# A change to a kernel

A Trainium2 kernel in raw Bass. Each change is traced through the code before it is run; then its result is given, and at the end why.

## The inputs

From the reference program:

~~~python
kernel_name = 'mk_adaln_ffn_d1_seqx_r4_3c47a5'
_drawn_inputs = setup_inputs
def setup_inputs(seed: int=0):
    np.random.seed(seed)
    _w = jnp.asarray
    def _rec_inputs():
        import jax
        import jax.numpy as jnp
        _rk = jax.random.key(seed)
        x = -7.109e-05 + 0.9999 * jax.random.normal(jax.random.fold_in(_rk, 1), (64, 64, 1024), jnp.float32)
        _lenS = 64 - jax.random.randint(jax.random.fold_in(_rk, 7), (64,), 0, max(1, 64 // 4) + 1, jnp.int32)
        _lenS2 = 64 - jax.random.randint(jax.random.fold_in(_rk, 8), (64,), 0, max(1, 64 // 4) + 1, jnp.int32)
        itok_B_0_15 = jax.random.randint(jax.random.fold_in(_rk, 11), (64,), 0, 16, jnp.int32)
        return (x, itok_B_0_15)
    x, itok_B_0_15 = _rec_inputs()
    def _L0_cond_setup():
        import jax, jax.numpy as jnp
        import numpy as np
        NUM_CONDITIONS = 16
        IN_CH = 64
        OUT_CH = 64
        B = 64
        T = 1024
        key = jax.random.key(seed)
        k_x, k_w, k_c = jax.random.split(key, 3)
        x = jax.random.normal(k_x, (B, IN_CH, T), dtype=jnp.float32)
        bound = float(np.sqrt(6.0 / IN_CH))
        weights = jax.random.uniform(k_w, (NUM_CONDITIONS, IN_CH, OUT_CH), dtype=jnp.float32, minval=-bound, maxval=bound)
        condition = jax.random.randint(k_c, (B,), 0, NUM_CONDITIONS, dtype=jnp.int64)
        return {'x': x, 'weights': weights, 'condition': condition}
    _L0_cond_all = _L0_cond_setup()
    _L0_cond_in = {k: v for k, v in _L0_cond_all.items() if k in ('weights',)}
    del _L0_cond_all
    def _L0_ffn_setup():
        import jax, jax.numpy as jnp
        import numpy as np
        import math
        B, S, IN, OUT = (4, 512, 1024, 1024)
        E, R, K = (8, 64, 128)
        SCALE = 64.0 / 64.0
        MULTIPLIER = 1.0
        key = jax.random.key(seed)
        ks = jax.random.split(key, 6)
        return {'x': jax.random.normal(ks[0], (B, S, IN), jnp.float32), 'W_org': jax.random.normal(ks[1], (OUT, IN), jnp.float32) * 0.02, 'lora_down': jax.random.normal(ks[2], (E, IN, R), jnp.float32) * 0.02, 'lora_up': jax.random.normal(ks[3], (E, R, OUT), jnp.float32) * 0.02, 'lora_keys': jax.random.normal(ks[4], (E, K), jnp.float32), 'Wq': jax.random.normal(ks[5], (K, IN), jnp.float32) * 0.02}
    _L0_ffn_all = _L0_ffn_setup()
    _L0_ffn_in = {k: v for k, v in _L0_ffn_all.items() if k in ('W_org', 'lora_down', 'lora_up', 'lora_keys', 'Wq')}
    del _L0_ffn_all
    return {'x': x, 'itok_B_0_15': itok_B_0_15, 'L0_cond_weights': _L0_cond_in['weights'], 'L0_ffn_W_org': _L0_ffn_in['W_org'], 'L0_ffn_lora_down': _L0_ffn_in['lora_down'], 'L0_ffn_lora_up': _L0_ffn_in['lora_up'], 'L0_ffn_lora_keys': _L0_ffn_in['lora_keys'], 'L0_ffn_Wq': _L0_ffn_in['Wq']}
def setup_inputs(seed=0):
    import zlib
    import numpy as np
    out = dict(_drawn_inputs(seed))
    spreads = {}
    factors = {'L0_ffn_lora_keys': 8.0, 'L0_ffn_Wq': 8.0}
    for name, (base, spread) in spreads.items():
        noise = np.random.default_rng([zlib.crc32(name.encode()), seed]).standard_normal(out[name].shape)
        drawn = base * np.exp(spread * noise) if base else spread * noise
        out[name] = jnp.asarray(drawn.astype(out[name].dtype))
    for name, factor in factors.items():
        out[name] = (out[name] * factor).astype(out[name].dtype)
    return out
~~~

## The kernel

This version passes the check below. Parts that the changes do not touch are left out, as marked.

~~~python
from contextlib import ExitStack
import concourse.bass as bass
from concourse import mybir
P = 128
F32 = mybir.dt.float32
F32R = mybir.dt.float32r
I32 = mybir.dt.int32
ALU = mybir.AluOpType
ACT = mybir.ActivationFunctionType
AX = mybir.AxisListType
PASSES = ((0, 0), (1, 0), (0, 1))
P1, P2, P6, P7, P5, P3, P4 = range(7)
# ... lines 13 to 24 left out
):
    B, C, IN = x.shape
    NCOND = cond_w.shape[0]
    OUT = w_org.shape[0]
    E, _, R = lora_down.shape
    K = wq.shape[0]
    ER = E * R
    BT = P // C
    T = B // BT
    NQ = T // 4
    NP = T // 2
    KC = IN // P
    EC = ER // P
    OC = OUT // P
    N = 512
    BQ = 4 * BT
    DP = 4
# ... lines 42 to 47 left out
    down_v = lora_down.rearrange("(n a) (k p) r -> n p (a k) r", n=DP, k=KC)
# ... lines 49 to 53 left out
    with ExitStack() as ctx:
# ... lines 55 to 58 left out
        def sem(name):
            return ctx.enter_context(nc.semaphore(name))
        tu = [at(f"tu_{s}", 28672 * n, [P, NS, 2, N], F32R) for n, s in enumerate("hl")]
        down = [at(f"down_{s}", 57344 + 16384 * n, [P, KC, ER], F32R) for n, s in enumerate("hl")]
        yq = [at(f"yq_{s}", 90112 + 16384 * n, [P, KC, N], F32R) for n, s in enumerate("hl")]
        y_full = at("y_full", 122880, [P, 8, 4, P])
# ... lines 65 to 69 left out
        wq_raw = at("wq_raw", 172032, [P, IN])
# ... lines 71 to 94 left out
        ident = small("ident", [P, P])
        ones_r = small("ones_r", [P, P], F32R)
        gate = small("gate", [P, E, KC])
        keys_sb = small("keys_sb", [E, K])
        keys_t = small("keys_t", [K, E])
# ... lines 100 to 113 left out
        h_ps = psum("h_ps", [P, 2, N])
        x_ps = psum("x_ps", [P, 2, N])
        w_ps = psum("w_ps", [P, 2, N])
        keys_ps = h_ps[:, 0, 0:E]
        gate_ps = h_ps[:, 1, 128:128 + KC * E].rearrange("p (k e) -> p k e", e=E)
        scores = h_ps[:, 1, 0:2 * BQ * E]
        cond_loaded = sem("cond_loaded")
        keys_loaded = sem("keys_loaded")
        x_loaded = [sem(f"x_loaded_{i}") for i in range(4)]
        cw_loaded = [sem(f"cw_loaded_{i}") for i in range(4)]
        down_loaded = [sem(f"down_loaded_{n}") for n in range(DP)]
        wq_loaded = sem("wq_loaded")
        up_loaded = [sem(f"up_loaded_{n}") for n in range(EC)]
# ... lines 127 to 135 left out
        keys_turned = sem("keys_turned")
        keys_ready = sem("keys_ready")
        gate_done = sem("gate_done")
        gate_ready = sem("gate_ready")
        down_hi = sem("down_hi")
        down_lo = [sem(f"down_lo_{n}") for n in range(DP)]
# ... lines 142 to 144 left out
        tu_lo_pool = sem("tu_lo_pool")
        y_done = sem("y_done")
# ... lines 147 to 155 stand in the diff
        z_lo = sem("z_lo")
        scores_done = sem("scores_done")
        scores_ready = sem("scores_ready")
# ... lines 159 to 164 left out
        h_done = sem("h_done")
        g_ready = sem("g_ready")
# ... lines 167 to 172 left out
        r4_ready = sem("r4_ready")
        c11_ready = sem("c11_ready")
        c12_ready = sem("c12_ready")
# ... lines 176 to 200 left out
        def raw_piece(n):
            return down_raw[n][:, :].rearrange("p (a k r) -> p a k r", a=EP, k=KC)
# ... lines 203 to 232 left out
        def _(sp):
            def load_x(t):
                i = t % 4
                if t >= 4:
                    sp.wait_ge(y_done, 2 * (t - 3))
                sp.dma_start(x_sb[:, i, :], x_v[t, :, :]).then_inc(x_loaded[i], 16)
            def load_cw(t):
                i = t % 4
                if t >= 4:
                    sp.wait_ge(cw_ready, t - 3)
# ... lines 243 to 248 stand in the diff
                t, r = n // 2, n % 2
                sp.wait_ge(*copied(n))
                sp.dma_start(y_dram[t // 2, :, 4 * r:4 * r + 4, t % 2, :],
                             y_full[:, n % 8, :, :]).then_inc(y_stored[n % 8], 16)
            def store_r(j, b, ready):
                sp.wait_ge(ready, j + 1)
                sp.dma_start(r_dram[j, :, b, :], blk[j % 2][:, b, :]).then_inc(r_stored[j % 2], 16)
            def load_org(c):
                if c < 4:
                    sp.wait_ge(y_done, 2 * (T - 3 + c))
                else:
                    sp.wait_ge(org_turned, 2 * (c - 3))
                sp.dma_start(x_sb[:, c % 4, :], org_v[c]).then_inc(org_loaded[c % 4], 16)
            def load_yb(p):
                for n in range(4 * p, 4 * p + 4):
                    sp.wait_ge(y_stored[n % 8], 16 * (n // 8 + 1))
# ... lines 265 to 271 left out
            def load_xb(p, h):
                sp.dma_start(blkx[:, h, :, :].rearrange("p n s -> p (n s)"), x_rows[p, h]).then_inc(xb_loaded[h], 16)
            def store_out(p, b, added):
                sp.wait_ge(x_added, 4 * p + added)
                h, n = b // 2, b % 2
                sp.dma_start(out_rows[p, h][:, n * N:(n + 1) * N], blk[p % 3][:, b, :]).then_inc(out_stored[p % 3], 16)
            load_x(0)
            load_x(1)
            sp.wait_ge(cond_loaded, 16)
            sp.wait_ge(first_steps, 1)
            load_cw(0)
# ... lines 283 to 303 stand in the diff
                load_cw(t)
                load_x(t)
            for q in range(NQ):
                j0, j1 = 2 * q, 2 * q + 1
# ... lines 308 to 323 left out
                if q == NQ - 1:
                    for s in (P1, P2, P4):
                        sp.wait_ge(ga_hi[s], NP - 1)
                        sp.wait_ge(ga_lo[s], NP - 1)
                    for s in range(4):
                        sp.wait_ge(s_ready[s], NP - 1)
# ... lines 330 to 346 left out
            for p in range(NP):
                store_out(p, 0, 1)
                store_out(p, 3, 2)
                if p + 2 < NP:
                    if p == 0:
                        sp.wait_ge(tb_hi, 7)
                        sp.wait_ge(tb_lo, 7)
                    else:
                        sp.wait_ge(out_stored[(p - 1) % 3], 64 * ((p - 1) // 3 + 1))
                    load_r(p + 2)
                    for n in (P1, P2, P4):
                        sp.wait_ge(ba_hi[n], p + 1)
                        sp.wait_ge(ba_lo[n], p + 1)
                    for n in range(4):
                        sp.wait_ge(bs_ready[n], p + 1)
# ... lines 362 to 367 left out
                    load_xb(p + 1, 1)
            for i in range(3):
# ... lines 370 to 381 stand in the diff
                if t >= 3:
                    pool.wait_ge(y_done, 2 * (t - 2))
                pool.tensor_copy(cws[:, t % 3, :, :, :],
                                 cw_sb[:, i, :, :].rearrange("p b (d h) -> p b h d", h=2)).then_inc(cw_ready, 1)
            def split_up(n, hi):
                pool.wait_ge(tu_hi, hi)
                pool.tensor_tensor(tu[1][:, n, :, :], TU[n], tu[0][:, n, :, :], ALU.subtract).then_inc(tu_lo_pool, 1)
            def split_down(n):
                pool.wait_ge(down_loaded[n], 16)
                pool.wait_ge(down_hi, n + 1)
                pool.tensor_tensor(down_piece(1, n), raw_piece(n), down_piece(0, n),
                                   ALU.subtract).then_inc(down_lo[n], 1)
# ... lines 394 to 400 left out
            pool.memset(ident[:, :], 0.0).then_inc(first_steps, 1)
            pool.memset(ones_r[:, :].bitcast(F32), 1.0).then_inc(first_steps, 1)
            pool.wait_ge(first_steps, 2)
            pool.affine_select(out=ident[:, :], in_=ident[:, :], compare_op=ALU.not_equal, fill=1.0,
                               base=0, pattern=[[-1, P]], channel_multiplier=1).then_inc(first_steps, 1)
# ... lines 406 to 432 stand in the diff
                add_x(p, 1, o12_ready)
# ... lines 434 to 441 stand in the diff
                for b in range(BT):
                    which = act.value_load(cond_sb[0:1, BT * t + b:BT * t + b + 1], min_val=0, max_val=NCOND - 1)
                    act.dma_start(cw_sb[b * C:(b + 1) * C, t % 4, b, :], cond_w[which, :, :]).then_inc(cw_loaded[t % 4], 16)
            def copy_y(n):
# ... lines 446 to 453 stand in the diff
                t, r = n // 2, n % 2
# ... lines 455 to 462 stand in the diff
            def split_z(q):
                act.wait_ge(z_ready, q + 1)
                copy(zs[:, 0, :], z[:, :], z_hi)
            def exps(q):
                act.wait_ge(sdiff_ready, q + 1)
                nc.scalar.activation(sexp[:, :, :], sdiff[:, :, :], ACT.Exp,
                                     scale=1.0 / (C * float(K) ** 0.5)).then_inc(sexp_ready, 1)
            def hi_block(j, n, h, c):
                act.wait_ge(g_ready, EC * (j // 2) + 2 * c + 2)
                if j == 0 and n == P1:
                    act.wait_ge(down_lo[2], 1)
                    act.wait_ge(down_lo[3], 1)
# ... lines 475 to 477 left out
            def hi_sum(j, n, s):
                act.wait_ge(s_ready[s], j + 1)
                if j >= 1:
                    act.wait_ge(up_done[n], j)
                copy(g_slot(0, n), g_sum(s), ga_hi[n])
            def take_r(j, b, after, ready):
                act.wait_ge(up_done[after], j + 1)
                if j < 2:
                    act.wait_ge(tu_hi, 6 + j)
                    act.wait_ge(tu_lo, 4 + j)
                else:
                    act.wait_ge(r_stored[j % 2], 64 * (j // 2))
                copy(blk[j % 2][:, b, :], x_ps[:, j % 2, :], ready)
            def split_up(n, value):
                act.wait_ge(tu_sum, value)
                copy(tu[0][:, n, :, :], TU[n], tu_hi)
            def split_org(n):
                copy(tb[0][n][:, :, :], TBF[n], tb_hi)
# ... lines 496 to 503 stand in the diff
                if c < 4:
                    copy(org_f[0][0][:, :, c * P:(c + 1) * P], y_ps[:, 0, :].rearrange("p (k n) -> p k n", k=4), org_a)
                else:
                    act.wait_ge(org_turned, 2 * c + 2)
                    copy(org_f[1][1][:, :, (c - 4) * P:(c - 3) * P],
# ... lines 509 to 514 left out
            def b_hi_sum(p, n, s):
# ... lines 516 to 518 left out
                copy(b_slot(0, n), b_sum(s), ba_hi[n])
            act.dma_start(cond_sb[:, :], cond_v).then_inc(cond_loaded, 16)
            act.dma_start(keys_sb[:, :], lora_keys).then_inc(keys_loaded, 16)
            act.wait_ge(cond_loaded, 16)
# ... lines 523 to 554 stand in the diff
                else:
                    take_org(0)
                if q == 0:
                    for m in range(EC):
# ... lines 559 to 564 stand in the diff
                else:
                    take_org(1)
                hi_block(j0, P1, 0, 0)
                hi_sum(j0, P7, 2)
                if q == 0:
                    split_up(P3, 0)
                if more:
                    copy_y(n + 4)
                    copy_y(n + 5)
                else:
                    take_org(2)
# ... lines 576 to 584 stand in the diff
                hi_block(j0, P2, 0, 1)
                if more:
                    copy_y(n + 7)
# ... lines 588 to 638 stand in the diff
                take_r(j1, 3, P5, r4_ready)
                if more:
                    split_y(n + 7)
                else:
                    act.wait_ge(up_done[P7], NP)
                    b_hi_block(0, P1, 0, 0)
                take_r(j1, 1, P3, c12_ready)
            act.wait_ge(up_done[P4], NP)
# ... lines 647 to 670 left out
        def _(dve):
            def sub(dst, a, b, done):
                nc.vector.tensor_tensor(dst, a, b, ALU.subtract).then_inc(done, 1)
            def add(dst, a, b, done):
                nc.vector.tensor_tensor(dst, a, b, ALU.add).then_inc(done, 1)
            def copy_y(n):
                dve.wait_ge(y_done, n + 1)
                nc.vector.tensor_copy(y_full[:, n % 8, :, :],
                                      y_bank(n).rearrange("p (k n) -> p k n", k=4)).then_inc(y_copied_dve, 1)
# ... lines 680 to 693 stand in the diff
                sub(down_piece(1, n), raw_piece(n), down_piece(0, n), down_lo[n])
            def gate_sums(q):
                dve.wait_ge(y_summed, 8 * q + 8)
                nc.vector.tensor_tensor(yg[:, :, :, :],
                                        ysum[:, :, :].rearrange("p k b -> p b k").unsqueeze(2).to_broadcast([P, BQ, E, KC]),
                                        gate[:, :, :].unsqueeze(1).to_broadcast([P, BQ, E, KC]),
                                        ALU.mult).then_inc(yg_ready, 1)
                dve.wait_ge(yg_ready, q + 1)
                if q >= 1:
                    dve.wait_ge(z_hi, q)
                nc.vector.tensor_reduce(z[:, :].rearrange("p (b e) -> p b e", b=BQ), yg[:, :, :, :], AX.X,
                                        ALU.add).then_inc(z_ready, 1)
            def split_z(q):
                dve.wait_ge(z_ready, q + 1)
                dve.wait_ge(z_hi, q + 1)
                sub(zs[:, 1, :], z[:, :], zs[:, 0, :], z_lo)
            def softmax_first(q):
                dve.wait_ge(scores_done, q + 1)
                nc.vector.tensor_reduce(ssb[:, :, :].rearrange("p b e -> p (b e)"),
                                        scores.rearrange("p (h n) -> p n h", h=2), AX.X,
                                        ALU.add).then_inc(scores_ready, 1)
                dve.wait_ge(scores_ready, q + 1)
                nc.vector.tensor_reduce(smax[:, :], ssb[:, :, :], AX.X, ALU.max).then_inc(smax_ready, 1)
                dve.wait_ge(smax_ready, q + 1)
                nc.vector.tensor_tensor(sdiff[:, :, :], ssb[:, :, :],
                                        smax[:, :].unsqueeze(2).to_broadcast([P, BQ, E]),
                                        ALU.subtract).then_inc(sdiff_ready, 1)
            def softmax_last(q):
                dve.wait_ge(sexp_ready, q + 1)
                nc.vector.tensor_reduce(ssum[:, :], sexp[:, :, :], AX.X, ALU.add).then_inc(ssum_ready, 1)
                dve.wait_ge(ssum_ready, q + 1)
                nc.vector.reciprocal(srec[:, :], ssum[:, :]).then_inc(srec_ready, 1)
                dve.wait_ge(srec_ready, q + 1)
                for e in range(2):
                    rows64 = slice(e * R, (e + 1) * R)
                    nc.vector.tensor_tensor(coef[rows64, :, :],
                                            sexp[rows64, :, :].rearrange("p b (m e) -> p m b e", e=2)[:, :, :, e],
                                            srec[rows64, :].unsqueeze(1).to_broadcast([R, EC, BQ]),
                                            ALU.mult).then_inc(coef_ready, 1)
            def scale_h(q, m):
                dve.wait_ge(coef_ready, 2 * q + 2)
                dve.wait_ge(h_done, EC * q + m + 1)
                if q == 0 and m == 0:
                    dve.wait_ge(down_lo[0], 1)
                    dve.wait_ge(down_lo[1], 1)
                if q >= 1:
# ... lines 740 to 746 stand in the diff
            def sum_1(j):
                dve.wait_ge(g_ready, EC * (j // 2) + 4)
                if j >= 1:
                    dve.wait_ge(ga_hi[P5], j)
                    dve.wait_ge(ga_lo[P5], j)
# ... lines 752 to 759 left out
            def sum_3(j):
                dve.wait_ge(g_ready, EC * (j // 2) + 2)
                if j >= 1:
                    dve.wait_ge(ga_hi[P7], j)
                    dve.wait_ge(ga_lo[P7], j)
                sub(g_sum(2), g_block(j, 0, 0), g_block(j, 1, 0), s_ready[2])
            def sum_4(j):
                dve.wait_ge(s_ready[1], j + 1)
                if j >= 1:
                    dve.wait_ge(ga_hi[P3], j)
                    dve.wait_ge(ga_lo[P3], j)
                sub(g_sum(3), g_block(j, 0, 1), g_sum(1), s_ready[3])
            def lo_block(j, n, h, c):
                dve.wait_ge(ga_hi[n], j + 1)
                dve.wait_ge(g_ready, EC * (j // 2) + 2 * c + 2)
                sub(g_slot(1, n), g_block(j, h, c), g_slot(0, n), ga_lo[n])
            def lo_sum(j, n, s):
                dve.wait_ge(ga_hi[n], j + 1)
                dve.wait_ge(s_ready[s], j + 1)
                sub(g_slot(1, n), g_sum(s), g_slot(0, n), ga_lo[n])
            def end_c11(j):
                dve.wait_ge(up_done[P2], j + 1)
                dve.wait_ge(r1_ready, j + 1)
                add(blk[j % 2][:, 0, :], w_ps[:, 0, :], blk[j % 2][:, 0, :], c11_ready)
            def end_c22(j):
                dve.wait_ge(up_done[P7], j + 1)
                dve.wait_ge(r4_ready, j + 1)
                add(blk[j % 2][:, 3, :], w_ps[:, 1, :], blk[j % 2][:, 3, :], c22_ready)
            def end_c21(j):
                dve.wait_ge(up_done[P4], j + 1)
                dve.wait_ge(r2_ready, j + 1)
                add(blk[j % 2][:, 2, :], w_ps[:, 1, :], blk[j % 2][:, 2, :], c21_ready)
            def split_up(n, value):
                dve.wait_ge(tu_hi, value)
                sub(tu[1][:, n, :, :], TU[n], tu[0][:, n, :, :], tu_lo)
            def split_org(n, value):
                dve.wait_ge(tb_hi, value)
                sub(tb[1][n][:, :, :], TBF[n], tb[0][n][:, :, :], tb_lo)
# ... lines 798 to 804 stand in the diff
                                      y_ps[:, 1, :].rearrange("p (k n) -> p k n", k=4)).then_inc(org_b, 1)
            def sum_org(c):
                cols = slice((c - 4) * P, (c - 3) * P)
                dve.wait_ge(org_turned, 2 * c + 1)
                dve.wait_ge(tb_lo, 1)
                b12 = y_ps[:, 0, :].rearrange("p (k n) -> p k n", k=4)
                sub(org_f[0][0][:, :, cols], b12, org_f[0][0][:, :, cols], t1_part)
                dve.wait_ge(org_c, c - 3)
                sub(org_f[0][1][:, :, cols], org_f[1][1][:, :, cols], b12, t3_part)
            def b_sum_1(p):
                dve.wait_ge(yb_loaded[p % 2], 32 * (p // 2 + 1))
                if p >= 1:
                    dve.wait_ge(ba_hi[P5], p)
                    dve.wait_ge(ba_lo[P5], p)
# ... lines 819 to 833 left out
            def b_sum_4(p):
                dve.wait_ge(bs_ready[1], p + 1)
                if p >= 1:
                    dve.wait_ge(ba_hi[P3], p)
                    dve.wait_ge(ba_lo[P3], p)
# ... lines 839 to 855 left out
            def end_o22(p):
                dve.wait_ge(base_done[P7], p + 1)
                dve.wait_ge(b4_ready, p + 1)
                add(blk[p % 3][:, 3, :], w_ps[:, 1, :], blk[p % 3][:, 3, :], o22_ready)
            def end_o21(p):
# ... lines 861 to 916 stand in the diff
                else:
                    take_org(2)
                if q == 0:
# ... lines 920 to 925 stand in the diff
                sum_1(j0)
                sum_2(j0)
                lo_block(j0, P2, 0, 1)
# ... lines 929 to 938 stand in the diff
                    sub(U21, U21, U22, tu_sum)
# ... lines 940 to 984 stand in the diff
            end_c21(NP - 1)
            b_lo_block(0, P2, 0, 1)
            split_org(P3, 3)
# ... lines 988 to 1028 left out
        def _(pe):
            def make_y(n):
# ... lines 1031 to 1038 left out
                elif n >= 8:
                    pe.wait_ge(*copied(n - 2))
                for k in range(4):
                    col = (4 * r + k) * P
                    mm = nc.tensor.matmul(y_bank(n)[:, k * P:(k + 1) * P], x_sb[:, i, col:col + P],
# ... lines 1044 to 1074 stand in the diff
                pe.wait_ge(ga_hi[n], j + 1)
                pe.wait_ge(ga_lo[n], j + 1)
                if j == 0:
                    pe.wait_ge(tu_hi, built)
                    if n in (P2, P3):
# ... lines 1080 to 1082 left out
                for e in range(2):
                    for i, (s, w) in enumerate(PASSES):
                        mm = nc.tensor.matmul(bank, ga[s][:, n, e, :], tu[w][:, n, e, :],
                                              start=(first and e == 0 and i == 0), stop=(e == 1 and i == 2),
                                              skip_group_check=True)
                mm.then_inc(up_done[n], 1)
            def up_1(j):
                if j >= 2:
                    pe.wait_ge(c12_ready, j - 1)
# ... lines 1092 to 1112 left out
            def turn_org(c):
# ... lines 1114 to 1123 left out
                for a in range(2):
                    for k in range(4):
                        col = (4 * a + k) * P
                        mm = nc.tensor.transpose(y_ps[:, a, k * P:(k + 1) * P], x_sb[:, c % 4, col:col + P], ident[:, :])
                    mm.then_inc(org_turned, 1)
            def base_product(p, n, bank, first, built):
# ... lines 1130 to 1134 left out
                for k in range(4):
                    for i, (s, w) in enumerate(PASSES):
                        mm = nc.tensor.matmul(bank, ba[s][n][:, k, :], tb[w][n][:, k, :],
                                              start=(first and k == 0 and i == 0), stop=(k == 3 and i == 2),
                                              skip_group_check=True)
                mm.then_inc(base_done[n], 1)
            def base_1(p):
# ... lines 1142 to 1145 left out
                else:
                    pe.wait_ge(c12_ready, NP)
# ... lines 1148 to 1163 left out
            def base_5(p):
                pe.wait_ge(b2_ready, p + 1)
                base_product(p, P5, x_ps[:, p % 2, :], False, 6)
            def base_3(p):
                pe.wait_ge(b4_ready, p + 1)
                base_product(p, P3, x_ps[:, p % 2, :], False, 3)
            def base_4(p):
# ... lines 1171 to 1200 stand in the diff
                    turn_org(4)
                up_6(j0)
                up_7(j0)
                if not more:
                    turn_org(5)
                up_5(j0)
                up_1(j1)
                if not more:
                    turn_org(6)
                up_3(j0)
                up_4(j0)
# ... lines 1212 to 1219 stand in the diff
                up_3(j1)
                up_4(j1)
# ... lines 1222 to 1249 left out
~~~

## The check

Each version is built for the chip and then run in the instruction-level simulator with its race detector on. The run must end, and the outputs must be finite and agree with the reference within bounds. A version can fail by a data race, a semaphore race, a deadlock, NaN or inf, wrong values, a read of memory that it has not written, or a refusal by the build. The simulator fills memory that was never written with NaN and refuses most reads of bytes that still belong to an earlier tile.

## Change 1, to the kernel above

~~~diff
--- before.py
+++ after.py
@@ -147,9 +147,9 @@
         y_copied = sem("y_copied")
         y_copied_dve = sem("y_copied_dve")
         y_summed = sem("y_summed")
-        y_hi = sem("y_hi")
-        y_lo_dve = sem("y_lo_dve")
-        y_lo_pool = sem("y_lo_pool")
+        y_hi = [sem(f"y_hi_{r}") for r in range(2)]
+        y_lo = [sem(f"y_lo_{r}") for r in range(2)]
+        h_part = sem("h_part")
         yg_ready = sem("yg_ready")
         z_ready = sem("z_ready")
         z_hi = sem("z_hi")
@@ -243,6 +243,8 @@
                 for b in range(BT):
                     which = sp.value_load(cond_sb[0:1, BT * t + b:BT * t + b + 1], min_val=0, max_val=NCOND - 1)
                     sp.dma_start(cw_sb[b * C:(b + 1) * C, i, b, :], cond_w[which, :, :]).then_inc(cw_loaded[i], 16)
+            def load_down(n):
+                sp.dma_start(raw_piece(n).rearrange("p a k r -> p (a k) r"), down_v[n]).then_inc(down_loaded[n], 16)
             def load_up(n):
                 sp.dma_start(up_raw[:, n, :, :].rearrange("p h s -> p (h s)"), up_v[n]).then_inc(up_loaded[n], 16)
             def store_y(n):
@@ -283,21 +285,25 @@
             load_x(2)
             load_cw(2)
             load_x(3)
+            load_down(0)
+            load_down(1)
             sp.dma_start(wq_raw[:, :], wq).then_inc(wq_loaded, 16)
             load_cw(4)
             load_x(4)
+            load_down(2)
+            load_down(3)
             store_y(0)
             store_y(1)
+            load_cw(5)
+            load_x(5)
             load_up(0)
+            load_up(1)
             store_y(2)
             store_y(3)
-            load_up(1)
-            load_cw(5)
-            load_x(5)
+            load_up(2)
+            load_up(3)
             store_y(4)
             store_y(5)
-            load_up(2)
-            load_up(3)
             store_y(6)
             store_y(7)
             for t in (6, 7):
@@ -370,12 +376,10 @@
                 sp.wait_ge(out_stored[i], 64 * ((NP - 1 - i) // 3 + 1))
         @block.gpsimd
         def _(pool):
-            def split_y(n):
-                t = n // 2
-                i = t % 4
-                pool.wait_ge(y_hi, n + 1)
-                pool.tensor_tensor(yq[1][:, 4:8, i * P:(i + 1) * P], y_full[:, n % 8, :, :],
-                                   yq[0][:, 4:8, i * P:(i + 1) * P], ALU.subtract).then_inc(y_lo_pool, 1)
+            def split_y(t):
+                pool.wait_ge(y_hi[1], t + 1)
+                pool.tensor_tensor(yq[1][:, 4:8, t * P:(t + 1) * P], y_full[:, 2 * t + 1, :, :],
+                                   yq[0][:, 4:8, t * P:(t + 1) * P], ALU.subtract).then_inc(y_lo[1], 1)
             def turn_cw(t):
                 i = t % 4
                 pool.wait_ge(cw_loaded[i], 16 * BT * (t // 4 + 1))
@@ -406,27 +410,23 @@
             turn_cw(0)
             turn_cw(1)
             turn_cw(2)
-            split_y(1)
             turn_cw(3)
-            split_y(3)
             turn_cw(4)
-            split_y(5)
-            split_y(7)
+            split_down(1)
+            for t in range(4):
+                split_y(t)
             turn_cw(5)
-            split_down(1)
-            turn_cw(6)
             split_down(2)
             split_down(3)
             for q in range(NQ - 1):
                 if q == 0:
+                    turn_cw(6)
                     split_up(P2, 2)
                     turn_cw(7)
                     split_up(P3, 3)
                 else:
                     for m in range(4):
                         turn_cw(4 * (q + 1) + m)
-                for i in range(4):
-                    split_y(8 * (q + 1) + 2 * i + 1)
             for p in range(NP):
                 add_x(p, 0, o11_ready)
                 add_x(p, 3, o22_ready)
@@ -434,8 +434,6 @@
                 add_x(p, 2, o21_ready)
         @block.scalar
         def _(act):
-            def load_down(n):
-                act.dma_start(raw_piece(n).rearrange("p a k r -> p (a k) r"), down_v[n]).then_inc(down_loaded[n], 16)
             def copy(dst, src, done):
                 nc.scalar.activation(dst, src, ACT.Copy).then_inc(done, 1)
             def load_cw(t):
@@ -446,8 +444,8 @@
                 t, r = n // 2, n % 2
                 act.wait_ge(y_done, n + 1)
                 if n >= 8:
-                    act.wait_ge(y_summed, n - 7)
-                    act.wait_ge((y_lo_dve, y_lo_pool)[r], t - 3)
+                    act.wait_ge(y_summed, max(n - 7, 8))
+                    act.wait_ge(y_lo[r], t - 3)
                     act.wait_ge(y_stored[n % 8], 16 * (n // 8))
                 copy(y_full[:, n % 8, :, :], y_bank(n).rearrange("p (k n) -> p k n", k=4), y_copied)
             def split_y(n):
@@ -455,8 +453,8 @@
                 i = t % 4
                 act.wait_ge(*copied(n))
                 if n >= 8:
-                    act.wait_ge(h_done, EC * (n // 8))
-                copy(yq[0][:, 4 * r:4 * r + 4, i * P:(i + 1) * P], y_full[:, n % 8, :, :], y_hi)
+                    act.wait_ge(*((h_part, n // 8) if r == 0 else (h_done, EC * (n // 8))))
+                copy(yq[0][:, 4 * r:4 * r + 4, i * P:(i + 1) * P], y_full[:, n % 8, :, :], y_hi[r])
             def split_down(n):
                 act.wait_ge(down_loaded[n], 16)
                 copy(down_piece(0, n), raw_piece(n), down_hi)
@@ -496,8 +494,8 @@
             def take_org(c):
                 act.wait_ge(org_turned, 2 * c + 1)
                 if c == 0:
-                    act.wait_ge(y_lo_dve, T)
-                    act.wait_ge(y_lo_pool, T)
+                    act.wait_ge(y_lo[0], T)
+                    act.wait_ge(y_lo[1], T)
                     act.wait_ge(y_summed, 2 * T)
                     for n in range(8):
                         act.wait_ge(y_stored[n], 16 * NQ)
@@ -523,32 +521,25 @@
             act.wait_ge(first_steps, 1)
             load_cw(1)
             load_cw(3)
-            load_down(0)
-            load_down(1)
             copy_y(0)
             split_y(0)
-            split_y(1)
             copy_y(2)
             split_y(2)
-            split_y(3)
-            split_down(0)
             copy_y(4)
             split_y(4)
-            split_y(5)
-            load_down(2)
+            split_down(0)
             copy_y(6)
             split_y(6)
-            split_y(7)
-            load_down(3)
             split_down(1)
-            split_z(0)
+            for t in range(4):
+                split_y(2 * t + 1)
             split_down(2)
-            exps(0)
             split_down(3)
             for q in range(NQ):
                 j0, j1 = 2 * q, 2 * q + 1
                 n = 8 * (q + 1)
                 more = q < NQ - 1
+                split_z(q)
                 if more:
                     copy_y(n)
                     copy_y(n + 1)
@@ -559,6 +550,7 @@
                         act.wait_ge(up_loaded[m], 16)
                     split_up(P1, 0)
                     split_up(P2, 0)
+                exps(q)
                 if more:
                     copy_y(n + 2)
                     copy_y(n + 3)
@@ -576,9 +568,11 @@
                 if q == 0:
                     split_up(P6, 3)
                     split_up(P7, 3)
-                if q == 0:
                     split_up(P5, 3)
                 if more:
+                    split_y(n)
+                    split_y(n + 2)
+                    split_y(n + 4)
                     copy_y(n + 6)
                 else:
                     take_org(3)
@@ -588,51 +582,43 @@
                 hi_sum(j0, P6, 1)
                 hi_sum(j0, P5, 0)
                 take_r(j0, 0, P1, r1_ready)
-                hi_sum(j0, P3, 3)
-                if more:
-                    split_y(n)
-                    if q == 0:
-                        split_up(P4, 4)
+                if more:
+                    split_y(n + 6)
                 else:
                     act.wait_ge(org_a, 4)
                     split_org(P1)
                 hi_block(j1, P1, 0, 0)
+                hi_sum(j0, P3, 3)
+                if q == 0:
+                    split_up(P4, 4)
                 take_r(j0, 2, P6, r2_ready)
                 hi_block(j0, P4, 1, 1)
-                if more:
-                    split_y(n + 1)
-                else:
+                if not more:
                     take_org(4)
+                take_r(j0, 3, P5, r4_ready)
                 hi_sum(j1, P6, 1)
-                take_r(j0, 3, P5, r4_ready)
-                if more:
-                    split_y(n + 2)
-                    split_z(q + 1)
-                else:
+                if not more:
                     take_org(5)
                 hi_block(j1, P2, 0, 1)
                 take_r(j1, 0, P1, r1_ready)
                 hi_sum(j1, P5, 0)
+                take_r(j0, 1, P3, c12_ready)
+                if more:
+                    split_y(n + 1)
+                hi_sum(j1, P7, 2)
                 if more:
                     split_y(n + 3)
-                take_r(j0, 1, P3, c12_ready)
-                hi_sum(j1, P7, 2)
-                if more:
-                    split_y(n + 4)
                 else:
                     take_org(6)
                     act.wait_ge(org_b, 4)
                     split_org(P2)
                 hi_sum(j1, P3, 3)
                 take_r(j1, 2, P6, r2_ready)
-                if more:
-                    split_y(n + 5)
-                else:
+                if not more:
                     take_org(7)
                 hi_block(j1, P4, 1, 1)
                 if more:
-                    split_y(n + 6)
-                    exps(q + 1)
+                    split_y(n + 5)
                 else:
                     act.wait_ge(org_c, 4)
                     split_org(P3)
@@ -680,14 +666,17 @@
             def sum_y(n):
                 t, r = n // 2, n % 2
                 dve.wait_ge(*copied(n))
+                if n >= 8:
+                    dve.wait_ge(yg_ready, n // 8)
                 nc.vector.tensor_reduce(ysum[:, 4 * r:4 * r + 4, BT * (t % 4):BT * (t % 4) + BT],
                                         y_full[:, n % 8, :, :].rearrange("p k (b d) -> p k b d", b=BT),
                                         AX.X, ALU.add).then_inc(y_summed, 1)
             def split_y(n):
-                i = (n // 2) % 4
-                dve.wait_ge(y_hi, n + 1)
-                sub(yq[1][:, 0:4, i * P:(i + 1) * P], y_full[:, n % 8, :, :],
-                    yq[0][:, 0:4, i * P:(i + 1) * P], y_lo_dve)
+                t, r = n // 2, n % 2
+                i = t % 4
+                dve.wait_ge(y_hi[r], t + 1)
+                sub(yq[1][:, 4 * r:4 * r + 4, i * P:(i + 1) * P], y_full[:, n % 8, :, :],
+                    yq[0][:, 4 * r:4 * r + 4, i * P:(i + 1) * P], y_lo[r])
             def split_down(n):
                 dve.wait_ge(down_loaded[n], 16)
                 dve.wait_ge(down_hi, n + 1)
@@ -740,7 +729,7 @@
                     for n in ((P1,), (P2, P4))[m // 2]:
                         dve.wait_ge(ga_hi[n], 2 * q)
                 nc.vector.tensor_tensor(g32[:, :, m, :].rearrange("p w (b d) -> p w b d", d=C),
-                                        h_ps[:, m % 2, :].rearrange("p (w b d) -> p w b d", w=2, d=C),
+                                        (x_ps, h_ps)[m // 2][:, m % 2, :].rearrange("p (w b d) -> p w b d", w=2, d=C),
                                         coef[:, m, :].rearrange("p (w b) -> p w b", w=2).unsqueeze(3).to_broadcast(
                                             [P, 2, BQ // 2, C]),
                                         ALU.mult).then_inc(g_ready, 1)
@@ -798,7 +787,7 @@
             def take_org(c):
                 dve.wait_ge(org_turned, 2 * c + 2)
                 if c == 0:
-                    dve.wait_ge(y_lo_pool, T)
+                    dve.wait_ge(y_lo[1], T)
                     for n in range(8):
                         dve.wait_ge(y_stored[n], 16 * NQ)
                 nc.vector.tensor_copy(org_f[1][0][:, :, c * P:(c + 1) * P],
@@ -861,56 +850,57 @@
                 dve.wait_ge(base_done[P4], p + 1)
                 dve.wait_ge(b2_ready, p + 1)
                 add(blk[p % 3][:, 2, :], w_ps[:, 1, :], blk[p % 3][:, 2, :], o21_ready)
+            dve.wait_ge(keys_turned, 1)
+            nc.vector.tensor_copy(keys_t[:, :], keys_ps).then_inc(keys_ready, 1)
             for i in range(4):
                 copy_y(2 * i + 1)
                 split_y(2 * i)
-                if i == 1:
+                if i == 2:
                     split_down(0)
-                elif i < 3:
-                    sum_y(2 * i)
-            dve.wait_ge(keys_turned, 1)
-            nc.vector.tensor_copy(keys_t[:, :], keys_ps).then_inc(keys_ready, 1)
-            for n in (1, 2, 3, 5, 6, 7):
+            for n in range(8):
                 sum_y(n)
             dve.wait_ge(gate_done, 1)
             nc.vector.tensor_copy(gate[:, :, :].rearrange("p e k -> p k e"), gate_ps).then_inc(gate_ready, 1)
             dve.wait_ge(gate_ready, 1)
-            gate_sums(0)
-            split_z(0)
-            softmax_first(0)
-            softmax_last(0)
             for q in range(NQ):
                 j0, j1 = 2 * q, 2 * q + 1
                 n = 8 * (q + 1)
                 more = q < NQ - 1
                 if q > 0:
                     end_c21(j0 - 1)
-                scale_h(q, 0)
+                gate_sums(q)
+                if q > 0:
+                    split_y(n - 3)
+                    split_y(n - 1)
+                split_z(q)
                 if more:
                     sum_y(n)
                     sum_y(n + 1)
                 else:
                     take_org(0)
-                scale_h(q, 1)
-                sum_3(j0)
-                lo_block(j0, P1, 0, 0)
-                lo_sum(j0, P7, 2)
                 if q == 0:
                     split_up(P1, 1)
                     dve.wait_ge(tu_lo, 1)
                     sub(U11, U12, U11, tu_sum)
+                softmax_first(q)
+                softmax_last(q)
+                scale_h(q, 0)
+                scale_h(q, 1)
                 if more:
                     sum_y(n + 2)
                     sum_y(n + 3)
                 else:
                     take_org(1)
+                sum_3(j0)
+                lo_block(j0, P1, 0, 0)
+                lo_sum(j0, P7, 2)
+                sum_3(j1)
                 if q == 0:
                     dve.wait_ge(tu_sum, 1)
                     sub(U12, U22, U12, tu_sum)
                     dve.wait_ge(tu_lo_pool, 2)
                     dve.wait_ge(tu_sum, 2)
                     sub(U22, U22, U11, tu_sum)
-                scale_h(q, 2)
                 if more:
                     sum_y(n + 4)
                     sum_y(n + 5)
@@ -920,6 +910,11 @@
                     split_up(P6, 4)
                     split_up(P7, 5)
                     split_up(P5, 6)
+                if more:
+                    split_y(n)
+                    split_y(n + 2)
+                    split_y(n + 4)
+                scale_h(q, 2)
                 scale_h(q, 3)
                 if not more:
                     take_org(3)
@@ -929,10 +924,10 @@
                 lo_sum(j0, P6, 1)
                 sum_4(j0)
                 lo_sum(j0, P5, 0)
-                end_c11(j0)
                 if more:
                     sum_y(n + 6)
                     sum_y(n + 7)
+                end_c11(j0)
                 lo_sum(j0, P3, 3)
                 if q == 0:
                     dve.wait_ge(tu_sum, 3)
@@ -940,45 +935,35 @@
                     split_up(P4, 7)
                 lo_block(j1, P1, 0, 0)
                 if more:
-                    split_y(n)
+                    split_y(n + 6)
                 else:
                     split_org(P1, 1)
                 sum_1(j1)
                 sum_2(j1)
-                sum_3(j1)
                 lo_block(j0, P4, 1, 1)
-                if more:
-                    gate_sums(q + 1)
-                else:
+                end_c22(j0)
+                if not more:
                     sum_org(4)
-                end_c22(j0)
                 lo_sum(j1, P6, 1)
                 lo_block(j1, P2, 0, 1)
-                if more:
-                    split_z(q + 1)
-                else:
+                sum_4(j1)
+                if not more:
                     sum_org(5)
-                sum_4(j1)
+                end_c21(j0)
                 lo_sum(j1, P5, 0)
                 if more:
-                    split_y(n + 2)
-                end_c21(j0)
+                    split_y(n + 1)
                 lo_sum(j1, P7, 2)
+                if more:
+                    split_y(n + 3)
+                else:
+                    sum_org(6)
+                end_c11(j1)
+                lo_sum(j1, P3, 3)
+                lo_block(j1, P4, 1, 1)
                 if not more:
-                    sum_org(6)
-                lo_sum(j1, P3, 3)
-                if more:
-                    split_y(n + 4)
-                    softmax_first(q + 1)
-                end_c11(j1)
-                lo_block(j1, P4, 1, 1)
-                if more:
-                    split_y(n + 6)
-                else:
                     sum_org(7)
                 end_c22(j1)
-                if more:
-                    softmax_last(q + 1)
             split_org(P2, 2)
             dve.wait_ge(up_done[P7], NP)
             b_lo_block(0, P1, 0, 0)
@@ -1044,31 +1029,44 @@
                                           cws[:, t % 3, :, :, :].rearrange("p b h d -> p (b h d)"),
                                           start=True, stop=True)
                 mm.then_inc(y_done, 1)
-            def make_h(q, m):
-                if m == 1:
-                    pe.wait_ge(gate_ready, 1)
-                    pe.wait_ge(scores_ready, q + 1)
-                if EC * q + m >= 2:
-                    pe.wait_ge(g_ready, EC * q + m - 1)
-                if q == 0:
-                    pe.wait_ge(down_hi, m + 1)
-                    pe.wait_ge(down_lo[m], 1)
+            def make_h(q, a, r):
+                bank = (x_ps, h_ps)[a]
+                pe.wait_ge(y_hi[r], 4 * q + 4)
+                pe.wait_ge(y_lo[r], 4 * q + 4)
+                if r == 0:
+                    if a == 0:
+                        pe.wait_ge(c12_ready, 2 * q)
+                    else:
+                        pe.wait_ge(scores_ready, q + 1)
+                        pe.wait_ge(g_ready, EC * q)
+                for m in range(2):
+                    if q == 0 and r == 0:
+                        pe.wait_ge(down_hi, 2 * a + m + 1)
+                        pe.wait_ge(down_lo[2 * a + m], 1)
+                    col = (2 * a + m) * P
+                    for k in range(4 * r, 4 * r + 4):
+                        for i, (s, w) in enumerate(PASSES):
+                            mm = nc.tensor.matmul(bank[:, m, :], down[w][:, k, col:col + P], yq[s][:, k, :],
+                                                  start=(k == 0 and i == 0), stop=(k == KC - 1 and i == 2),
+                                                  skip_group_check=True)
+                    if r == 1:
+                        mm.then_inc(h_done, 1)
+                if a == 1 and r == 0:
+                    mm.then_inc(h_part, 1)
+            def make_gate():
+                pe.wait_ge(keys_ready, 1)
+                pe.wait_ge(wq_loaded, 16)
                 for k in range(KC):
-                    if m == 0 and k == 0:
-                        pe.wait_ge(y_hi, 8 * q + 7)
-                        pe.wait_ge(y_lo_dve, 4 * q + 4)
-                    if m == 0 and k == 4:
-                        pe.wait_ge(y_hi, 8 * q + 8)
-                        pe.wait_ge(y_lo_pool, 4 * q + 4)
-                    for i, (s, w) in enumerate(PASSES):
-                        mm = nc.tensor.matmul(h_ps[:, m % 2, :], down[w][:, k, m * P:(m + 1) * P], yq[s][:, k, :],
-                                              start=(k == 0 and i == 0), stop=(k == KC - 1 and i == 2))
-                mm.then_inc(h_done, 1)
+                    mm = nc.tensor.matmul(gate_ps[:, k, :], wq_raw[:, k * P:(k + 1) * P], keys_t[:, :],
+                                          start=True, stop=True)
+                mm.then_inc(gate_done, 1)
             def make_scores(q):
                 pe.wait_ge(z_hi, q + 1)
                 pe.wait_ge(z_lo, q + 1)
                 if q >= 1:
                     pe.wait_ge(g_ready, EC * q)
+                else:
+                    pe.wait_ge(gate_ready, 1)
                 nc.tensor.matmul(scores, ones_r[:, :], zs[:, :, :].rearrange("p h n -> p (h n)"),
                                  start=True, stop=True).then_inc(scores_done, 1)
             def up_product(j, n, bank, first, built):
@@ -1171,30 +1169,27 @@
                 pe.wait_ge(o22_ready, p + 1)
                 base_product(p, P4, w_ps[:, 1, :], False, 7)
             pe.wait_ge(first_steps, 4)
+            pe.wait_ge(keys_loaded, 16)
+            nc.tensor.transpose(keys_ps, keys_sb[:, :], ident[0:E, 0:E]).then_inc(keys_turned, 1)
             for n in range(8):
                 make_y(n)
-                if n == 3:
-                    pe.wait_ge(keys_loaded, 16)
-                    nc.tensor.transpose(keys_ps, keys_sb[:, :], ident[0:E, 0:E]).then_inc(keys_turned, 1)
-            pe.wait_ge(keys_ready, 1)
-            pe.wait_ge(wq_loaded, 16)
-            for k in range(KC):
-                mm = nc.tensor.matmul(gate_ps[:, k, :], wq_raw[:, k * P:(k + 1) * P], keys_t[:, :],
-                                      start=True, stop=True)
-            mm.then_inc(gate_done, 1)
             for q in range(NQ):
                 j0, j1 = 2 * q, 2 * q + 1
                 n = 8 * (q + 1)
                 more = q < NQ - 1
-                for m in range(EC):
-                    make_h(q, m)
-                    if q == 0 and m == 0:
-                        make_scores(0)
-                    if more:
-                        make_y(n + 2 * m)
-                        make_y(n + 2 * m + 1)
-                    else:
-                        turn_org(m)
+                for a in range(2):
+                    for r in range(2):
+                        m = 2 * a + r
+                        make_h(q, a, r)
+                        if m == 0 and q == 0:
+                            make_gate()
+                        if m == 1:
+                            make_scores(q)
+                        if more:
+                            make_y(n + 2 * m)
+                            make_y(n + 2 * m + 1)
+                        else:
+                            turn_org(m)
                 up_1(j0)
                 up_2(j0)
                 if not more:
@@ -1212,8 +1207,6 @@
                 if not more:
                     turn_org(7)
                 up_6(j1)
-                if more:
-                    make_scores(q + 1)
                 up_2(j1)
                 up_5(j1)
                 up_7(j1)
~~~

### Trace

1. The hunks, in order.
- Semaphores: `y_hi`, `y_lo` become pairs by half r; `h_part` is new; the separate DVE and Pool lo counts go.
- SP: `load_down` moves here from ACT; the first loads and stores are reordered.
- Pool: `split_y` only for t = 0..3; its later odd splits go; `turn_cw(6)` moves.
- ACT: `copy_y` waits `y_summed >= max(n-7, 8)`; even splits wait `h_part`; `split_z(q)`, `exps(q)` move into iteration q; splits, `take_r` and `take_org` are reordered.
- DVE: `sum_y` gains a `yg_ready` wait; `scale_h` reads `x_ps` for m = 0,1 and `h_ps` for m = 2,3; softmax moves into iteration q; `sum_3(j1)`, `end_c22`, `end_c21`, `sum_org` are reordered.
- PE: `make_h(q, a, r)` accumulates half the k range for two banks; `make_gate` and `make_scores` move; the key transpose comes first.

2. Sizes: C=64 gives BT=2, T=32, NQ=8, NP=16, BQ=8, KC=8, ER=512, EC=4. Scores take 2·8·8 = 128 columns of `h_ps` bank 1 and `gate_ps` takes 128..191, so they are disjoint.

3. Do the split accumulation groups survive? `make_h(q,0,0)` opens one group in each `x_ps` bank with `start=(k == 0 and i == 0)`; `make_h(q,0,1)` continues them. Between them PE writes the gate in `h_ps` bank 1 at q=0, and y in `y_ps` for n>=8. The scores come after r=1 of a=0 and before a=1. Between `make_h(q,1,0)` and `make_h(q,1,1)` only `y_ps` is written. By the Trainium skill on PSUM a first matmul clears bits in its own bank and quadrants only, so no group is cut.

4. Can `x_ps` or `h_ps` be overwritten too early? `make_h(q,0,0)` waits `c12_ready >= 2q`; at q=1 that is both takes of j=0,1, the last ACT reads. `up_1(j0)` waits `ga_hi[P1] >= j0+1`, set after `act.wait_ge(g_ready, EC * (j // 2) + 2 * c + 2)`, so both `x_ps` banks have been scaled. For a=1 the wait is `scores_ready >= q+1` and `g_ready >= 4q`. Closed by those waits. The early map `y_bank` is left out.

5. Counts. `h_done` rises only under `if r == 1`, twice per a, four per q; `scale_h(q,m)` waits `4q+m+1`. `h_part` rises once per q after all reads of k 0..3, and `split_y(8)` waits 1. For `y_lo[1]`, Pool gives 1..4 and DVE gives 5 onward; DVE's t=4 split needs `y_hi[1] >= 5`, which needs `h_done >= 4`, which needs PE to have seen `y_lo[1] >= 4`. The two incrementers are ordered. Odd splits at q=0 are 9, 11, and at q=1 begin with 13, 15 (`n - 3`, `n - 1`, n=16), in order.

6. Buffers. `sum_y(8)` waits `yg_ready >= 1`, so `ysum` has been read. `copy_y(23)` waits `y_lo[1] >= 8`, met by `split_y(15)` at the head of q=1. `sum_3(1)` waits `ga_hi[P7] >= 1` and `ga_lo[P7] >= 1`, so `g_sum(2)` is free. `load_down` targets lie in addresses left out; the later users still wait `down_lo`.

7. Does the h phase stall at q=0? PE `make_h(0,0,0)` needs `down_lo[1]` from Pool, which needs `down_hi >= 2`; ACT issues `split_down(1)` before the odd splits. The scores need z from DVE and ACT `split_z(0)`; those need `gate_done`, already issued on PE. ACT `exps(0)` needs `sdiff_ready`, for which DVE needs, beyond the scores, only `copy_y(8)`, `copy_y(9)` and P1's split, all earlier on ACT. `make_y(12)` needs `copied(10)`, after `exps(0)`, before which DVE needs nothing of y 10. No cycle.

8. Second half, q=0. ACT `split_up(P4, 4)` needs `tu_sum` 4, which DVE gives after `lo_sum(j0, P3, 3)`; that needs `hi_sum(j0, P3, 3)`, now directly before the split on ACT. `end_c22(0)` waits `r4_ready >= 1`: ACT `take_r(j0, 3, P5, r4_ready)` waits `up_done[P5] >= 1`, and PE reaches `up_5(0)` straight after `up_7(0)` while `more` holds. Closed for q = 0..6.

9. Last iteration, q=7, j0=14, j1=15, `more` false. Here the branches add `turn_org` on PE. PE order: `up_1(14)`, `up_2(14)`, `turn_org(4)`, `up_6(14)`, `up_7(14)`, `turn_org(5)`, `up_5(14)`. ACT: `take_r(14,2)`, `hi_block(14,P4)`, `take_org(4)`, `take_r(14,3,P5)`. DVE: `lo_block(14,P4)`, `end_c22(14)`, then `sum_org(4)`. The old DVE code had `sum_org(4)` before `end_c22(j0)`. Is that swap harmless?

10. `turn_org(5)` transposes into `y_ps[:, a, ...]` for a=0 and 1, the same two banks as `turn_org(4)`. `sum_org(4)` reads `b12 = y_ps[:, 0, :]` in two subtractions (`t1_part`, `t3_part`). So `turn_org(5)` cannot safely begin before `sum_org(4)` has read bank 0. The wait list of `turn_org` is left out, but without such a wait nothing would hold the write behind the reads.

11. With that wait the chain runs as follows.
- PE at `turn_org(5)` waits for DVE `sum_org(4)`.
- DVE is held before it at `end_c22(14)`, by `dve.wait_ge(r4_ready, j + 1)`, value 15.
- The fifteenth `r4_ready` comes from ACT `take_r(14, 3, P5, r4_ready)`, behind `act.wait_ge(up_done[after], j + 1)`, that is `up_done[P5] >= 15`.
- The fifteenth `up_done[P5]` comes from PE `up_5(14)`, which stands after `turn_org(5)`.

Can another increment serve? `r4_ready` has no other source printed, `up_done[P5]` has one per `up_product`, and by q=7 only 14 of each have come. Each instruction stream waits in its own program order, so the four links form a closed loop. The old order had DVE finish `sum_org(4)` first, needing only `org_turned >= 9` and `org_c >= 1`, both available before `up_5(14)`.

12. Elsewhere in the tail, `sum_org(5)` follows `sum_4(15)` and precedes `end_c21(14)`, while PE `turn_org(6)` precedes `up_3(14)` and `up_4(14)`; that pair alone would not stick. `take_org(0)` waits both `y_lo` at T=32, met by DVE `split_y(61)` and `split_y(63)` at the head of q=7. Steps 3 to 8 left no earlier race or wrong count.

13. Weighing: the certain fault is the swap of `end_c22(j0)` and `sum_org(4)` in the last iteration, independent of timing. If the unseen wait of `turn_org` did not cover DVE's read, the fault would be a PSUM race instead, but the printed tail makes that wait necessary. Nothing before q=7 stops the run, so the forecast is a deadlock among PE, DVE and ACT.

Verdict before the run: it deadlocks (chance of passing: 4 in 100).

### Result

The version deadlocked.

~~~text
DeadlockException: Deadlock detected!
simulate(): machine quiescent with 6 timeline(s) still parked — deadlock:
  Core 0: DVE waits for ACT, ACT waits for PE, PE waits for DVE.
  Core 0: DVE is stuck at I-4980 (TensorTensor, kernel.py:661): r4_ready (Sem208) is 14 and must be >= 15. ACT I-3219 (Activation, kernel.py:438) would add 1, but comes 1 instruction after I-3218, where ACT is stuck; 1 more instruction would add to it.
  Core 0: ACT is stuck at I-3218 (EventSemaphore, just before kernel.py:438): up_done_4 (Sem203) is 14 and must be >= 15. PE I-8331 (Matmult, kernel.py:1083) would add 1, but comes 15 instructions after I-8314, where PE is stuck; 1 more instruction would add to it.
  Core 0: PE is stuck at I-8314 (EventSemaphore, just before kernel.py:1125): t1_part (Sem217) is 0 and must be >= 1. DVE I-4983 (TensorTensor, kernel.py:659) would add 1, but comes 2 instructions after I-4980, where DVE is stuck; 3 more instructions would add to it.
  Core 0: SP is stuck at I-1331 (DMACopy, kernel.py:257): c22_ready (Sem212) is 14 and must be >= 15. DVE I-4980 (TensorTensor, kernel.py:661) would add 1, but DVE is stuck at it; 1 more instruction would add to it.
  Core 0: PL is stuck at I-1915 (EventSemaphore, just before kernel.py:402): o11_ready (Sem250) is 0 and must be >= 1. DVE I-5080 (TensorTensor, kernel.py:661) would add 1, but comes 60 instructions after I-4980, where DVE is stuck; 15 more instructions would add to it.
~~~

## Trying a fix

Step 11 found this cycle: DVE at r4_ready 14 of 15, ACT at up_done_4 14 of 15, PE at t1_part 0 of 1. SP and Pool wait downstream. The repair must put sum_org(4), the source of t1_part, before end_c22(j0) again.

~~~diff
--- before.py
+++ after.py
@@ -942,7 +942,7 @@
                 sum_2(j1)
                 lo_block(j0, P4, 1, 1)
-                end_c22(j0)
                 if not more:
                     sum_org(4)
+                end_c22(j0)
                 lo_sum(j1, P6, 1)
                 lo_block(j1, P2, 0, 1)
~~~

sum_org(4) needs org_turned 9, tb_lo 1 and org_c 1, all available before turn_org(5). PE can then reach up_5(14), ACT can raise r4_ready to 15, and end_c22(14) follows. sum_org(5) to sum_org(7) also need only earlier PE work by this recount. No count changes. The remaining risk is a race or wait in the base products, which this run never reached and whose lines are partly left out. Chance of passing: 85 in 100.

The patched version passed the check.

The pass bears out the forecast: the ring opens and no second fault lay behind it in the simulator; the patched version was not run on a chip. The patch cures the fault. It takes back one swap of the change, so in the last iteration `end_c22(14)` again stands behind `sum_org(4)`; for `more` true nothing differs. The later pairs of `sum_org` and the end steps needed no mending.

## Why change 1 failed

The rule comes from the code: an engine's stream stops at an unmet wait, so an instruction that another engine waits for must not stand behind a wait that can be met, directly or through a third engine, only by work that comes after that other engine's wait. Before the change, `sum_org(4)` stood first on DVE and protected these lines.

A chip would hang too (not run): the Trainium skill's page "Debugging Trainium Hangs" names unsatisfiable semaphore waits as a cause, and the ring depends on no timing.

The trace in hindsight. The trace's forecast was right, by the right cause: steps 9 to 11 decided it.

Step 11 is false in "needing only `org_turned >= 9` and `org_c >= 1`": `sum_org` also has `dve.wait_ge(tb_lo, 1)`, met earlier by DVE's own `split_org(P1, 1)`. Step 12 is false in "both `y_lo` at T=32, met by DVE `split_y(61)` and `split_y(63)`": those raise only `y_lo[1]`; `y_lo[0]` gets its 32nd increment from `split_y(62)` in q=6.

Step 10 rested on left-out waits of `turn_org`, and step 13's claim that the tail makes such a wait necessary was inference. The message settles it: PE does wait for DVE's `t1_part`. The pass of the patched version supports the closings of steps 3 to 8 in the simulator only.

To carry over. When instructions on one engine are reordered, do this for every branch and iteration: take each wait of the one moved earlier and follow its producer through the other engines' program order, checking that nothing on the way to that producer waits for the instruction it overtook.
